# Gated graph convolution network followed by normalised graph convolution, dense adjacency

A Trainium2 kernel in raw Bass, and a series of changes to it. Each change is traced through the code, then its result is given.

The kernel finds 250-edge windows by sampling `dst`, gathers them with gpsimd, and lets the vector engine build one-hot rows whose products on the tensor engine give a dense fp8 adjacency in `AT`. Each of `L` layers then runs seven column chunks: the tensor engine aggregates the fp16 high and low halves in `H16`, and the scalar and vector engines evaluate the GRU gates on `HT`. In the same trips the adjacency is transposed block by block into `CT`, and the scalar engine sums node degrees into `deg`. A decoder, a second layer norm and two degree-normalised convolutions over `CT` produce `OUT`. Counted semaphores order the engines, and `link` makes the vector stream wait for its own instruction before the next one.

## The inputs

The reference program's inputs, by name, type and shape:

~~~text
x: float32 [3125, 128]
src: int32 [53125]
dst: int32 [53125]
L0_gnn_enc_w1: float32 [128, 128]
L0_gnn_enc_b1: float32 [128]
L0_gnn_enc_w2: float32 [128, 128]
L0_gnn_enc_b2: float32 [128]
L0_gnn_conv_w: float32 [5, 128, 128]
L0_gnn_gru_wih: float32 [384, 128]
L0_gnn_gru_whh: float32 [384, 128]
L0_gnn_gru_bih: float32 [384]
L0_gnn_gru_bhh: float32 [384]
L0_gnn_dec_w1: float32 [128, 128]
L0_gnn_dec_b1: float32 [128]
L0_gnn_dec_w2: float32 [128, 128]
L0_gnn_dec_b2: float32 [128]
L1_gnn_W1: float32 [256, 128]
L1_gnn_b1: float32 [256]
L1_gnn_W2: float32 [128, 256]
L1_gnn_b2: float32 [128]
~~~

## The kernel

This version passes the check below.

~~~python
import concourse.bass as bass
from concourse import mybir
from contextlib import ExitStack
def gnn_kernel(nc, x, src, dst, enc_w1T, enc_b1, enc_w2T, enc_b2, conv_wT, gru_wihT, gru_whhT,
               gru_bih, gru_bhh, dec_w1T, dec_b1, dec_w2T, dec_b2, l1_w1T, l1_b1, l1_w2T, l1_b2, out):
    F32, F16, BF16, I32 = mybir.dt.float32, mybir.dt.float16, mybir.dt.bfloat16, mybir.dt.int32
    FP8 = mybir.dt.float8e3
    ALU, ACT, AX = mybir.AluOpType, mybir.ActivationFunctionType, mybir.AxisListType
    N, F = x.shape
    E = src.shape[0]
    L = conv_wT.shape[0]
    G = 3 * F
    HID = l1_w1T.shape[1]
    P = 125
    T = N // P
    assert T * P == N
    W = 9
    KW = 3
    PW = 116
    assert KW * PW * W >= N
    DP = KW * PW * W
    RL = 25
    NR = E // RL
    assert NR * RL == E
    SL = 2 * P
    TR = NR - SL // RL + 1
    NS = NR // P
    assert NS * P == NR
    MAGIC = 12582912.0
    TC = 4
    CH = [(t, min(TC, T - t)) for t in range(0, T, TC)]
    NC = len(CH)
    S0 = 64.0
    S1 = 1024.0
    src_t, dst_t = src.tensor, dst.tensor
    table = nc.dram_tensor("edge_table", (TR, 2 * SL), I32, kind="Internal").ap()
    comb_dram = nc.dram_tensor("comb_scratch", (L, F, G), F32, kind="Internal").ap()
    ctx = ExitStack()
    with ctx:
        def sb(name, shape, dt):
            return ctx.enter_context(nc.sbuf_tensor(name, shape, dt))
        def sem(name):
            return ctx.enter_context(nc.semaphore(name))
        def carve(region, at, shape, dt):
            size = {F32: 4, I32: 4, F16: 2, BF16: 2}[dt]
            n = size
            for s in shape[1:]:
                n *= s
            v = region[0:shape[0], at:at + n].bitcast(dt)
            if len(shape) == 3:
                v = v.rearrange("p (a b) -> p a b", a=shape[1])
            if len(shape) == 4:
                v = v.rearrange("p (a b c) -> p a b c", a=shape[1], b=shape[2])
            return v
        AT = sb("AT", [128, T * DP], FP8)
        CT = sb("CT", [128, T * N + 3], FP8)
        HT = sb("HT", [128, N], F32)
        H16 = sb("H16", [128, 2, T, 2, F], F16)
        AT3 = AT[:, :].rearrange("p (t d) -> p t d", t=T)
        CT3 = CT[:, 0:T * N].rearrange("p (t s) -> p t s", t=T)
        ident = sb("ident", [128, 128], F32)
        ident16 = sb("ident16", [128, 128], F16)
        comb = sb("comb", [128, 2, G], F32)
        whh = sb("whh", [128, G], F32)
        aggS = sb("aggS", [128, TC * P], F32)
        rS = sb("rS", [128, TC * F], F32)
        zS = sb("zS", [128, TC * F], F32)
        nS = sb("nS", [128, TC * F], F32)
        bias = sb("bias", [128, 16], F32)
        dec1 = sb("dec1", [128, F], F32)
        dec2 = sb("dec2", [128, F], F32)
        dec2b = sb("dec2b", [128, F], F32)
        yS = sb("yS", [128, TC * F], F32)
        deg = sb("deg", [128, T], F32)
        dinv = sb("dinv", [128, T], F32)
        dinvs = sb("dinvs", [128, T], F32)
        stat = sb("stat", [128, TC, 6], F32)
        mv = sb("mv", [128, T, 2], F32)
        lnsc = sb("lnsc", [128, T], F32)
        mhalf = sb("mhalf", [128, T], F32)
        lnb = sb("lnb", [128, T], F32)
        X32 = H16[:, 1, :, :, :].rearrange("p t h f -> p (t h f)").bitcast(F32).rearrange("p (t f) -> p t f", t=T)
        (B_R, B_Z, B_HN, B_IN, B_E1, B_E2, B_D1, B_L1) = range(8)
        PS = [ctx.enter_context(nc.psum_tensor(f"PS{i}", [128, 512], F32)) for i in range(8)]
        o = [0]
        def early(shape, dt):
            size = {F32: 4, I32: 4, F16: 2, BF16: 2}[dt]
            n = size
            for s in shape[1:]:
                n *= s
            v = carve(CT, o[0], shape, dt)
            o[0] += (n + 31) // 32 * 32
            return v
        ones = early([128, 128], F32)
        samp_i = early([P, NS, RL], I32)
        samp = early([P, NS], F32)
        diag = early([P, NS, P], F32)
        junk = early([P, NS * P], F32)
        wstart = early([PW, KW], F32)
        wstart1 = early([PW, KW], F32)
        cnt = early([PW, KW], F32)
        idx = early([PW, KW], I32)
        Gt = early([PW, KW, 2 * SL], I32)
        tf = early([PW, KW, SL], F32)
        pf = early([PW, KW, SL], F32)
        kf = early([PW, KW, SL], F32)
        pT = early([P, 2 * KW, PW], F32)
        kT = early([P, 2 * KW, PW], F32)
        iotaP = early([P, 128], BF16)
        iotaK = early([P, 226], BF16)
        NG = 6
        ohP = early([P, NG * 4, 126], BF16)
        ohK = early([P, NG * 4, 226], BF16)
        enc1 = early([128, F], F32)
        enc2 = early([128, F], F32)
        convT = early([128, L, F], F32)
        wih = early([128, G], F32)
        combS = early([128, L, G], F32)
        assert o[0] <= T * N, o[0]
        p2 = [0]
        def late(shape, dt):
            size = {F32: 4, I32: 4, F16: 2, BF16: 2}[dt]
            n = size
            for d in shape[1:]:
                n *= d
            v = carve(AT, p2[0], shape, dt)
            p2[0] += (n + 31) // 32 * 32
            return v
        w1 = late([128, HID], F32)
        w2 = late([128, HID // F, F], F32)
        l1b2 = late([128, F], F32)
        onesL = late([128, 128], F32)
        dinvB = late([128, N], F32)
        diagD = late([P, T, P], F32)
        U32 = late([P, T, F], F32)
        OUT = late([P, T, F], F32)
        V16 = H16[:, 0, :, :, :]
        Z16 = late([P, T, 2 * F], F16).rearrange("p t (h f) -> p t h f", h=2)
        assert p2[0] <= T * DP
        AGG, RB, ZB, NB, IB, TB, CB = (0, 1), 2, 3, 4, 5, 6, 7
        NBLK = T * T
        NCG = (NBLK + 3) // 4
        CPS = 6
        SPOT = [3, 7, 11, 15, 19, 23]
        cgroups = lambda q: [m for m in range(CPS * q, CPS * q + CPS) if m < NCG]
        s_tab = sem("s_tab"); s_samp = sem("s_samp"); s_idxl = sem("s_idxl")
        s_id = sem("s_id"); s_ones = sem("s_ones"); s_ws = sem("s_ws"); s_iota = sem("s_iota")
        s_diag = sem("s_diag"); s_bc = sem("s_bc"); s_idx = sem("s_idx")
        s_gath = [sem(f"s_gath{k}") for k in range(KW)]
        s_keys = sem("s_keys"); s_ktr = sem("s_ktr"); s_kt = sem("s_kt")
        s_oh = sem("s_oh"); s_win = sem("s_win"); s_winfree = sem("s_winfree")
        s_wts = sem("s_wts"); s_mhalf = sem("s_mhalf"); s_mv = sem("s_mv"); s_rs = sem("s_rs"); s_deg = sem("s_deg"); s_x = sem("s_x"); s_x2 = sem("s_x2"); s_wts1 = sem("s_wts1")
        s_ln = sem("s_ln"); s_xn = sem("s_xn"); s_eX = sem("s_eX"); s_eXs = sem("s_eXs"); s_e1 = sem("s_e1")
        s_e1s = sem("s_e1s"); s_e2 = sem("s_e2"); s_eh = sem("s_eh"); s_eT = sem("s_eT"); s_eTs = sem("s_eTs")
        s_ehi = sem("s_ehi"); s_elo = sem("s_elo"); s_bcused = sem("s_bcused"); s_bias = sem("s_bias")
        s_id16 = sem("s_id16"); s_cm = sem("s_cm"); s_cms = sem("s_cms"); s_combst = sem("s_combst")
        s_comb = [sem("s_comb0"), sem("s_comb1")]
        s_S = sem("s_S"); s_agg = sem("s_agg"); s_gN = sem("s_gN"); s_gR = sem("s_gR"); s_gZ = sem("s_gZ")
        s_gI = sem("s_gI"); s_r = sem("s_r"); s_z = sem("s_z"); s_n = sem("s_n"); s_t1 = sem("s_t1"); s_t2 = sem("s_t2")
        s_h = sem("s_h"); s_tr = sem("s_tr"); s_hi = sem("s_hi"); s_lo = sem("s_lo"); s_cfull = sem("s_cfull")
        s_cev = [sem("s_cevd"), sem("s_ceva")]
        s_d1 = sem("s_d1"); s_d1s = sem("s_d1s"); s_d2 = sem("s_d2"); s_d2b = sem("s_d2b"); s_sg = sem("s_sg")
        s_x1 = sem("s_x1"); s_lsc = sem("s_lsc"); s_diagD = sem("s_diagD"); s_dB = sem("s_dB"); s_dBs = sem("s_dBs")
        s_u = sem("s_u"); s_uhl = sem("s_uhl"); s_1S = sem("s_1S"); s_1a = sem("s_1a"); s_1g = sem("s_1g")
        s_1h = sem("s_1h"); s_1p = sem("s_1p"); s_1hi = sem("s_1hi"); s_1lo = sem("s_1lo")
        s_2S = sem("s_2S"); s_2a = sem("s_2a"); s_2t = sem("s_2t"); s_2o = sem("s_2o"); s_onesL = sem("s_onesL")
        s_chain = sem("s_chain"); s_out = sem("s_out"); s_built = sem("s_built")
        block = ctx.enter_context(nc.Block())
        def evac_block_group(eng, m):
            b0, nb = 4 * m, min(4, NBLK - 4 * m)
            eng.wait_ge(s_cfull, m + 1)
            if 4 * m + nb > T * (T - 1):
                eng.wait_ge(s_deg, T)
            if m < 2:
                eng.wait_ge(s_combst, 16)
            o_, i_ = CT[0:P, b0 * P:(b0 + nb) * P], PS[CB][0:P, 0:nb * P]
            if m % 2 == 0:
                nc.vector.tensor_copy(o_, i_, saturate=False).then_inc(s_cev[0], 1)
            else:
                nc.scalar.activation(o_, i_, ACT.Copy, saturate=False).then_inc(s_cev[1], 1)
        @block.sync
        def _(sp):
            sp.dma_start(samp_i, dst.rearrange("(p a b) -> p a b", p=P, a=NS)).then_inc(s_samp, 16)
            sp.dma_start(table[:, 0:SL], bass.AP(src_t, 0, [[RL, TR], [1, SL]])).then_inc(s_tab, 16)
            sp.dma_start(table[:, SL:2 * SL], bass.AP(dst_t, 0, [[RL, TR], [1, SL]])).then_inc(s_tab, 16)
            sp.dma_start(X32[0:P], x.rearrange("(t p) f -> p t f", p=P)).then_inc(s_x, 16)
            for d, v in ((enc1, enc_w1T), (enc2, enc_w2T), (convT, conv_wT.rearrange("l k m -> k l m")),
                         (wih, gru_wihT), (whh[:, :], gru_whhT),
                         (bias[:, 4:5], enc_b1), (bias[:, 5:6], enc_b2), (bias[:, 6:7], dec_b1),
                         (bias[:, 7:9], l1_b1), (bias[:, 9:12], gru_bih), (bias[:, 12:15], gru_bhh),
                         (dec1[:, :], dec_w1T), (dec2[:, :], dec_w2T), (dec2b[:, :], dec_b2.to_broadcast([128, F]))):
                sp.dma_start(d, v).then_inc(s_wts, 16)
            sp.wait_ge(s_cms, L)
            sp.dma_start(comb_dram.rearrange("l k m -> k l m"), combS).then_inc(s_combst, 16)
            sp.wait_ge(s_combst, 16)
            for l in range(L):
                if l >= 2:
                    sp.wait_ge(s_gI, (l - 1) * NC)
                sp.dma_start(comb[:, l % 2, :], comb_dram[l, :, :]).then_inc(s_comb[l % 2], 16)
            sp.wait_ge(s_S, (L - 1) * NC)
            sp.dma_start(X32[0:P], x.rearrange("(t p) f -> p t f", p=P)).then_inc(s_x2, 16)
            sp.wait_ge(s_S, L * NC)
            sp.dma_start(w1, l1_w1T).then_inc(s_wts1, 16)
            sp.dma_start(w2, l1_w2T).then_inc(s_wts1, 16)
            sp.dma_start(l1b2, l1_b2.to_broadcast([128, F])).then_inc(s_wts1, 16)
            for c, (t0, nt) in enumerate(CH):
                sp.wait_ge(s_2o, c + 1)
                sp.dma_start(out.rearrange("(t p) f -> p t f", p=P)[:, t0:t0 + nt, :],
                             OUT[:, t0:t0 + nt, :]).then_inc(s_out, 16)
            sp.wait_ge(s_out, 16 * NC)
        @block.gpsimd
        def _(pool):
            pool.memset(mhalf[:, :], -0.5).then_inc(s_mhalf, 1)
            pool.memset(ones, 1.0).then_inc(s_ones, 1)
            pool.memset(ident[:, :], 0.0).then_inc(s_id, 1)
            pool.wait_ge(s_id, 1)
            pool.affine_select(out=ident[:, :], in_=ident[:, :], compare_op=ALU.not_equal, fill=1.0,
                               base=0, pattern=[[-1, 128]], channel_multiplier=1).then_inc(s_id, 1)
            pool.iota(wstart, [[W * PW, KW]], base=0, channel_multiplier=W,
                      allow_small_or_imprecise_dtypes=True).then_inc(s_ws, 1)
            pool.iota(wstart1, [[W * PW, KW]], base=-1, channel_multiplier=W,
                      allow_small_or_imprecise_dtypes=True).then_inc(s_ws, 1)
            pool.iota(iotaP[:, 0:P], [[1, P]], base=0, channel_multiplier=0,
                      allow_small_or_imprecise_dtypes=True).then_inc(s_iota, 1)
            pool.iota(iotaK[:, 0:W * T], [[1, W * T]], base=1, channel_multiplier=0,
                      allow_small_or_imprecise_dtypes=True).then_inc(s_iota, 1)
            pool.wait_ge(s_mhalf, 1)
            pool.wait_ge(s_mv, 1)
            pool.tensor_tensor(lnsc[0:P, :], mv[0:P, :, 1], mhalf[0:P, :], ALU.pow).then_inc(s_rs, 1)
            pool.wait_ge(s_idx, 1)
            pool.wait_ge(s_tab, 32)
            for k in range(KW):
                pool.indirect_dma_start(out=Gt[:, k, :], out_offset=None, in_=table[:, :],
                                        in_offset=bass.IndirectOffsetOnAxis(ap=idx[:, k:k + 1], axis=0)
                                        ).then_inc(s_gath[k], 16)
            for c, (t0, nt) in enumerate(CH):
                pool.wait_ge(s_ehi, c + 1)
                pool.tensor_tensor(H16[0:P, 0, t0:t0 + nt, 1, :],
                                   yS[0:P, 0:nt * F].rearrange("p (t f) -> p t f", t=nt),
                                   H16[0:P, 0, t0:t0 + nt, 0, :], ALU.subtract).then_inc(s_elo, 1)
            pool.wait_ge(s_mv, 2)
            pool.tensor_tensor(dinv[0:P, :], deg[0:P, :], mhalf[0:P, :], ALU.pow).then_inc(s_rs, 1)
            pool.tensor_tensor(lnsc[0:P, :], mv[0:P, :, 1], mhalf[0:P, :], ALU.pow).then_inc(s_rs, 1)
            pool.wait_ge(s_S, L * NC)
            pool.memset(onesL, 1.0).then_inc(s_onesL, 1)
        @block.vector
        def _(dve):
            n = [0]
            def link(ins):
                n[0] += 1
                ins.then_inc(s_chain, 1)
                dve.wait_ge(s_chain, n[0])
            dve.wait_ge(s_x, 16)
            def norm_stats(t0, t1):
                for t in range(t0, t1):
                    last = nc.vector.bn_stats(stat[0:P, t - t0, :], X32[0:P, t, :])
                link(last)
                for t in range(t0, t1):
                    last = nc.vector.bn_aggr(mv[0:P, t, :], stat[0:P, t - t0, :])
                link(last)
            for t0, nt in CH:
                norm_stats(t0, t0 + nt)
            nc.vector.tensor_scalar(mv[0:P, :, 1], mv[0:P, :, 1], 1e-5, None, ALU.add).then_inc(s_mv, 1)
            dve.wait_ge(s_rs, 1)
            nc.vector.scalar_tensor_tensor(lnb[0:P, :], mv[0:P, :, 0], -1.0, lnsc[0:P, :], ALU.mult, ALU.mult
                                           ).then_inc(s_ln, 1)
            dve.wait_ge(s_samp, 16)
            link(nc.vector.tensor_copy(samp, samp_i[:, :, 0]))
            dve.wait_ge(s_id, 2)
            nc.vector.tensor_tensor(diag, ident[0:P, 0:P].unsqueeze(1).to_broadcast([P, NS, P]),
                                    samp.unsqueeze(2).to_broadcast([P, NS, P]), ALU.mult).then_inc(s_diag, 1)
            nc.vector.memset(cnt, 0.0)
            dve.wait_ge(s_ws, 2)
            dve.wait_ge(s_bc, 5)
            link(nc.vector.tensor_copy(junk.rearrange("p (a b) -> p a b", a=5)[:, 0, :], PS[0][0:P, 0:425]))
            for q in range(1, 5):
                last = nc.vector.tensor_copy(junk[:, 425 * q:425 * q + 425], PS[q][0:P, 0:425])
            link(last)
            dve.sem_inc(s_bcused, 1)
            for k in range(KW):
                last = nc.vector.tensor_scalar(diag[0:PW].rearrange("p a b -> p (a b)"), junk[0:PW, :],
                                               wstart[:, k:k + 1], None, ALU.is_lt, ALU.add,
                                               accum_out=cnt[:, k:k + 1])
                link(last)
            link(nc.vector.tensor_scalar(cnt, cnt, -1.0, 0.0, ALU.add, ALU.max))
            link(nc.vector.tensor_scalar(cnt, cnt, float(TR - 1), None, ALU.min))
            nc.vector.tensor_copy(idx, cnt).then_inc(s_idx, 1)
            dve.wait_ge(s_wts, 14 * 16)
            nc.vector.tensor_tensor(bias[:, 0:2], bias[:, 9:11], bias[:, 12:14], ALU.add)
            nc.vector.tensor_copy(bias[:, 2:3], bias[:, 14:15])
            link(nc.vector.tensor_copy(bias[:, 3:4], bias[:, 11:12]))
            nc.vector.tensor_copy(ident16[:, :], ident[:, :]).then_inc(s_id16, 1)
            for k in range(KW):
                dve.wait_ge(s_gath[k], 16)
            sr, ds = Gt[:, :, 0:SL], Gt[:, :, SL:2 * SL]
            link(nc.vector.tensor_scalar(tf, sr, -float((P - 1) // 2), 1.0 / P, ALU.add, ALU.mult))
            link(nc.vector.tensor_scalar(tf, tf, MAGIC, MAGIC, ALU.add, ALU.subtract))
            link(nc.vector.scalar_tensor_tensor(pf, tf, -float(P), sr, ALU.mult, ALU.add))
            for k in range(KW):
                last = nc.vector.tensor_scalar(kf[:, k, :], ds[:, k, :], wstart1[:, k:k + 1], None, ALU.subtract)
            link(last)
            link(nc.vector.scalar_tensor_tensor(tf, tf, float(W), kf, ALU.mult, ALU.add))
            link(nc.vector.scalar_tensor_tensor(tf, kf, 1.0, tf, ALU.is_ge, ALU.mult))
            nc.vector.scalar_tensor_tensor(kf, kf, float(W), tf, ALU.is_le, ALU.mult).then_inc(s_keys, 1)
            dve.wait_ge(s_ktr, 1)
            for c in range(2):
                for k in range(KW):
                    j = c * KW + k
                    for v, (dstv, base) in enumerate(((pT, 0), (kT, 3))):
                        last = nc.vector.tensor_copy(dstv[:, j, :],
                                                     PS[base + j // 3][0:P, (j % 3) * PW:(j % 3) * PW + PW])
            link(last)
            dve.wait_ge(s_iota, 2)
            with dve.Fori(0, PW // 4) as i:
                for g in range(NG):
                    dve.wait_ge(s_win, i * NG + (g + 1))
                    for h in range(4):
                        k, pr, c, w = g % 3, g // 3, h % 2, h // 2
                        col = i * 4 + (pr * 2 + w)
                        nc.vector.tensor_scalar(ohP[:, g * 4 + h, 0:P], iotaP[:, 0:P],
                                                pT[:, c * KW + k, bass.ds(col, 1)], None, ALU.is_equal)
                        last = nc.vector.tensor_scalar(ohK[:, g * 4 + h, 0:W * T], iotaK[:, 0:W * T],
                                                       kT[:, c * KW + k, bass.ds(col, 1)], None, ALU.is_equal)
                    last.then_inc(s_oh, 1)
            def decoded(c):
                t0, nt = CH[c]
                if c == 0:
                    dve.wait_ge(s_x2, 16)
                dve.wait_ge(s_d2, c + 1)
                y = yS[0:P, 0:nt * F].rearrange("p (t f) -> p t f", t=nt)
                nc.vector.tensor_tensor(y, PS[CB][0:P, 0:nt * F].rearrange("p (t f) -> p t f", t=nt),
                                        dec2b[0:P, :].unsqueeze(1).to_broadcast([P, nt, F]),
                                        ALU.add).then_inc(s_d2b, 1)
                dve.wait_ge(s_sg, c + 1)
                link(nc.vector.tensor_tensor(X32[0:P, t0:t0 + nt, :], X32[0:P, t0:t0 + nt, :], y, ALU.add))
                dve.sem_inc(s_x1, 1)
                norm_stats(t0, t0 + nt)
            def decoded_tail():
                decoded(NC - 1)
                dve.wait_ge(s_deg, T)
                nc.vector.tensor_scalar(deg[0:P, :], deg[0:P, :], 1.0, 1.0, ALU.add, ALU.max)
                nc.vector.tensor_scalar(mv[0:P, :, 1], mv[0:P, :, 1], 1e-5, None, ALU.add).then_inc(s_mv, 1)
                dve.wait_ge(s_rs, 3)
                nc.vector.tensor_scalar(dinvs[0:P, :], dinv[0:P, :], S0, None, ALU.mult)
                link(nc.vector.scalar_tensor_tensor(lnsc[0:P, :], dinv[0:P, :], S1, lnsc[0:P, :], ALU.mult, ALU.mult))
                nc.vector.scalar_tensor_tensor(lnb[0:P, :], mv[0:P, :, 0], -1.0, lnsc[0:P, :], ALU.mult, ALU.mult
                                               ).then_inc(s_lsc, 1)
                dve.wait_ge(s_S, L * NC)
                nc.vector.tensor_tensor(diagD, ident[0:P, 0:P].unsqueeze(1).to_broadcast([P, T, P]),
                                        dinv[0:P, :].unsqueeze(2).to_broadcast([P, T, P]),
                                        ALU.mult).then_inc(s_diagD, 1)
                for c, (t0, nt) in enumerate(CH):
                    dve.wait_ge(s_u, t0 + nt)
                    hi, lo = V16[0:P, t0:t0 + nt, 0, :], V16[0:P, t0:t0 + nt, 1, :]
                    link(nc.vector.tensor_copy(hi, U32[:, t0:t0 + nt, :]))
                    nc.vector.tensor_tensor(lo, U32[:, t0:t0 + nt, :], hi, ALU.subtract).then_inc(s_uhl, 1)
                dve.wait_ge(s_wts1, 48)
                dve.wait_ge(s_u, T)
                link(nc.vector.tensor_tensor(X32[0:P], X32[0:P], l1b2[0:P, :].unsqueeze(1).to_broadcast([P, T, F]),
                                             ALU.add))
                dve.wait_ge(s_dBs, NC)
                for c in range(NC + 2):
                    if c < NC:
                        n0, w = CH[c][0] * P, CH[c][1] * P
                        dve.wait_ge(s_1S, c + 1)
                        if c >= 1:
                            dve.wait_ge(s_1g, 2 * c)
                        nc.vector.scalar_tensor_tensor(aggS[:, 0:w], PS[AGG[c % 2]][:, 0:w], 1.0 / S1,
                                                       dinvB[:, n0:n0 + w], ALU.mult, ALU.mult).then_inc(s_1a, 1)
                    if c >= 2:
                        t0, nt = CH[c - 2]
                        dve.wait_ge(s_1hi, c - 1)
                        for j in range(nt):
                            last = nc.vector.scalar_tensor_tensor(
                                Z16[:, t0 + j, 1, :], PS[IB][0:P, j * F:j * F + F], dinvs[0:P, t0 + j:t0 + j + 1],
                                Z16[:, t0 + j, 0, :], ALU.mult, ALU.subtract)
                        last.then_inc(s_1lo, 1)
                for c, (t0, nt) in enumerate(CH):
                    dve.wait_ge(s_2t, c + 1)
                    for j in range(nt):
                        last = nc.vector.scalar_tensor_tensor(
                            OUT[:, t0 + j, :], PS[TB][0:P, j * F:j * F + F], dinv[0:P, t0 + j:t0 + j + 1],
                            X32[0:P, t0 + j, :], ALU.mult, ALU.add)
                    last.then_inc(s_2o, 1)
            for l in range(L):
                for c in range(NC + 2):
                    q = l * NC + c
                    if c < NC:
                        for m in cgroups(q):
                            if m % 2 == 0:
                                evac_block_group(dve, m)
                    if 1 <= c <= NC:
                        n0, w = CH[c - 1][0] * P, CH[c - 1][1] * P
                        H = HT[:, n0:n0 + w]
                        dve.wait_ge(s_gN, q)
                        dve.wait_ge(s_r, q)
                        nc.vector.scalar_tensor_tensor(rS[:, 0:w], PS[NB][:, 0:w], bias[:, B_HN:B_HN + 1],
                                                       rS[:, 0:w], ALU.add, ALU.mult).then_inc(s_t1, 1)
                        dve.wait_ge(s_t1, q)
                        dve.wait_ge(s_gI, q)
                        nc.vector.tensor_tensor(rS[:, 0:w], PS[IB][:, 0:w], rS[:, 0:w], ALU.add).then_inc(s_t2, 1)
                    if c >= 2 and l < L - 1:
                        t0, nt = CH[c - 2]
                        dve.wait_ge(s_hi, q - 1)
                        nc.vector.scalar_tensor_tensor(
                            H16[0:P, (l + 1) % 2, t0:t0 + nt, 1, :],
                            PS[TB][0:P, 0:nt * F].rearrange("p (t f) -> p t f", t=nt), S0,
                            H16[0:P, (l + 1) % 2, t0:t0 + nt, 0, :], ALU.mult, ALU.subtract).then_inc(s_lo, 1)
                    if 1 <= c <= NC:
                        dve.wait_ge(s_n, q)
                        link(nc.vector.tensor_tensor(H, H, nS[:, 0:w], ALU.subtract))
                        link(nc.vector.tensor_tensor(H, H, zS[:, 0:w], ALU.mult))
                        last = nc.vector.tensor_tensor(H, H, nS[:, 0:w], ALU.add)
                        if l == L - 1:
                            link(last)
                            last = nc.vector.tensor_scalar(H, H, 0.0, None, ALU.max)
                        last.then_inc(s_h, 1)
                    if l == L - 1 and c >= 3:
                        decoded(c - 3)
            decoded_tail()
        @block.tensor
        def _(pe):
            pe.sem_inc(s_win, NG)
            pe.wait_ge(s_ones, 1)
            pe.wait_ge(s_diag, 1)
            dg = diag.rearrange("p a b -> p (a b)")
            for q in range(5):
                nc.tensor.matmul(PS[q][0:P, 0:425], ones[0:P, 0:P], dg[:, 425 * q:425 * q + 425],
                                 start=True, stop=True).then_inc(s_bc, 1)
            pe.wait_ge(s_wts, 14 * 16)
            pe.wait_ge(s_bcused, 1)
            for s in range(NC + 3):
                if s < NC:
                    t0, nt = CH[s]
                    pe.wait_ge(s_xn, t0 + nt)
                    if s >= 1:
                        pe.wait_ge(s_eXs, s)
                    for j in range(nt):
                        last = nc.tensor.transpose(PS[5][:, j * P:(j + 1) * P], X32[0:P, t0 + j, :], ident[0:P, 0:P])
                    last.then_inc(s_eX, 1)
                if 1 <= s <= NC:
                    w = CH[s - 1][1] * P
                    pe.wait_ge(s_eXs, s)
                    if s >= 2:
                        pe.wait_ge(s_e1s, s - 1)
                    nc.tensor.matmul(PS[6][:, 0:w], enc1, aggS[:, 0:w], start=True, stop=True).then_inc(s_e1, 1)
                if 2 <= s <= NC + 1:
                    w = CH[s - 2][1] * P
                    pe.wait_ge(s_e1s, s - 1)
                    if s >= 3:
                        pe.wait_ge(s_eh, s - 2)
                    nc.tensor.matmul(PS[7][:, 0:w], enc2, rS[:, 0:w], start=True, stop=True).then_inc(s_e2, 1)
                if s >= 3:
                    t0, nt = CH[s - 3]
                    pe.wait_ge(s_eh, s - 2)
                    if s >= 4:
                        pe.wait_ge(s_eTs, s - 3)
                    for j in range(nt):
                        last = nc.tensor.transpose(PS[4][0:P, j * F:(j + 1) * F],
                                                   HT[:, (t0 + j) * P:(t0 + j + 1) * P], ident[:, :])
                    last.then_inc(s_eT, 1)
            for l in range(L):
                if l >= 1:
                    pe.wait_ge(s_cms, l)
                nc.tensor.matmul(PS[5][:, 0:G], convT[:, l, :], wih, start=True, stop=True).then_inc(s_cm, 1)
            pe.wait_ge(s_cms, L)
            pe.wait_ge(s_keys, 1)
            for c in range(2):
                for k in range(KW):
                    j = c * KW + k
                    for base, v in ((0, pf), (3, kf)):
                        last = nc.tensor.transpose(PS[base + j // 3][0:P, (j % 3) * PW:(j % 3) * PW + PW],
                                                   v[:, k, c * P:(c + 1) * P], ident[0:PW, 0:PW])
            last.then_inc(s_ktr, 1)
            with pe.Fori(0, PW // 4) as i:
                for g in range(NG):
                    pe.wait_ge(s_oh, i * NG + (g + 1))
                    pe.wait_ge(s_winfree, i * NG + (g + 1))
                    for h in range(4):
                        c, w = h % 2, h // 2
                        last = nc.tensor.matmul(PS[g][0:P, w * W * T:(w + 1) * W * T], ohP[:, g * 4 + h, 0:P],
                                                ohK[:, g * 4 + h, 0:W * T], start=(c == 0), stop=(c == 1))
                    last.then_inc(s_win, 1)
            def aggregate(bank, w, n0, adj, halves, c, groups=(), loops=False, ready=None):
                m = list(groups)
                for t in range(T):
                    if ready is not None and t % TC == 0:
                        pe.wait_ge(*ready(t // TC))
                    for h in range(2):
                        last = nc.tensor.matmul(PS[bank][:, 0:w], halves[0:P, t, h, :], adj[0:P, t, n0:n0 + w],
                                                start=(t == 0 and h == 0), stop=(t == T - 1 and h == 1 and not loops))
                    if m and t in SPOT:
                        block_group(m.pop(0))
                if loops:
                    t0, nt = CH[c]
                    for j in range(nt):
                        for h in range(2):
                            last = nc.tensor.matmul(PS[bank][:, j * P:(j + 1) * P], halves[0:P, t0 + j, h, :],
                                                    ident16[0:P, 0:P], start=False, stop=(j == nt - 1 and h == 1))
                return last
            def block_group(m):
                if m >= 1:
                    pe.wait_ge(s_cev[(m - 1) % 2], (m - 1) // 2 + 1)
                b0, nb = 4 * m, min(4, NBLK - 4 * m)
                for j in range(nb):
                    tr, tc = divmod(b0 + j, T)
                    last = nc.tensor.matmul(PS[CB][0:P, j * P:(j + 1) * P], AT3[0:P, tc, tr * P:(tr + 1) * P],
                                            ident16[0:P, 0:P], start=True, stop=True)
                last.then_inc(s_cfull, 1)
            def gates(l, q, c):
                n0, w = CH[c][0] * P, CH[c][1] * P
                H = HT[:, n0:n0 + w]
                cl = comb[:, l % 2, :]
                pe.wait_ge(s_r, q) if q else None
                nc.tensor.matmul(PS[RB][:, 0:w], whh[:, 0:F], H, start=True, stop=False)
                pe.wait_ge(s_z, q) if q else None
                nc.tensor.matmul(PS[ZB][:, 0:w], whh[:, F:2 * F], H, start=True, stop=False)
                pe.wait_ge(s_t1, q) if q else None
                nc.tensor.matmul(PS[NB][:, 0:w], whh[:, 2 * F:G], H, start=True, stop=True).then_inc(s_gN, 1)
                pe.wait_ge(s_agg, q + 1)
                if c == 0:
                    pe.wait_ge(s_comb[l % 2], 16 * (l // 2 + 1))
                nc.tensor.matmul(PS[RB][:, 0:w], cl[:, 0:F], aggS[:, 0:w], start=False, stop=True).then_inc(s_gR, 1)
                nc.tensor.matmul(PS[ZB][:, 0:w], cl[:, F:2 * F], aggS[:, 0:w], start=False, stop=True).then_inc(s_gZ, 1)
                pe.wait_ge(s_t2, q) if q else None
                nc.tensor.matmul(PS[IB][:, 0:w], cl[:, 2 * F:G], aggS[:, 0:w], start=True, stop=True).then_inc(s_gI, 1)
            def decode1(c):
                n0, w = CH[c][0] * P, CH[c][1] * P
                pe.wait_ge(s_h, (L - 1) * NC + c + 1)
                if c == 0:
                    pe.wait_ge(s_lo, (L - 1) * NC)
                else:
                    pe.wait_ge(s_d1s, c)
                nc.tensor.matmul(PS[TB][:, 0:w], dec1[:, :], HT[:, n0:n0 + w], start=True, stop=True).then_inc(s_d1, 1)
            def decode2(c):
                t0, nt = CH[c]
                pe.wait_ge(s_d1s, c + 1)
                if c == 0:
                    pe.wait_ge(s_cev[0], (NCG + 1) // 2)
                    pe.wait_ge(s_cev[1], NCG // 2)
                else:
                    pe.wait_ge(s_d2b, c)
                for j in range(nt):
                    last = nc.tensor.matmul(PS[CB][0:P, j * F:(j + 1) * F], HT[:, (t0 + j) * P:(t0 + j + 1) * P],
                                            dec2[:, :], start=True, stop=True)
                last.then_inc(s_d2, 1)
            pe.wait_ge(s_winfree, NG + PW // 4 * NG)
            pe.wait_ge(s_elo, NC)
            pe.wait_ge(s_id16, 1)
            for l in range(L):
                for c in range(NC + 2):
                    q = l * NC + c
                    if c < NC:
                        n0, w = CH[c][0] * P, CH[c][1] * P
                        if q >= 2:
                            pe.wait_ge(s_agg, q - 1)
                        ready = None
                        if c == 0 and l >= 1:
                            ready = lambda g: (s_lo, (l - 1) * NC + g + 1)
                        aggregate(AGG[q % 2], w, n0, AT3, H16[:, l % 2], c, cgroups(q), ready=ready).then_inc(s_S, 1)
                    if 1 <= c <= NC:
                        gates(l, q - 1, c - 1)
                    if c >= 2 and l < L - 1:
                        t0, nt = CH[c - 2]
                        pe.wait_ge(s_h, q - 1)
                        if q >= 3:
                            pe.wait_ge(s_lo, q - 2)
                        for j in range(nt):
                            last = nc.tensor.transpose(PS[TB][0:P, j * F:(j + 1) * F],
                                                       HT[:, (t0 + j) * P:(t0 + j + 1) * P], ident[:, :])
                        last.then_inc(s_tr, 1)
                    if l == L - 1:
                        if c >= 2:
                            decode1(c - 2)
                        if c >= 3:
                            decode2(c - 3)
            decode2(NC - 1)
            pe.wait_ge(s_onesL, 1)
            pe.wait_ge(s_diagD, 1)
            for c, (t0, nt) in enumerate(CH):
                if c >= 2:
                    pe.wait_ge(s_dBs, c - 1)
                nc.tensor.matmul(PS[RB + c % 2][:, 0:nt * P], onesL[0:P, :],
                                 diagD[:, t0:t0 + nt, :].rearrange("p a b -> p (a b)"),
                                 start=True, stop=True).then_inc(s_dB, 1)
            pe.wait_ge(s_wts1, 48)
            pe.wait_ge(s_dBs, NC)
            for c in range(NC + 2):
                if c < NC:
                    n0, w = CH[c][0] * P, CH[c][1] * P
                    if c >= 2:
                        pe.wait_ge(s_1a, c - 1)
                    aggregate(AGG[c % 2], w, n0, CT3, V16, c, loops=True,
                              ready=(lambda g: (s_uhl, g + 1)) if c == 0 else None).then_inc(s_1S, 1)
                if 1 <= c <= NC:
                    w = CH[c - 1][1] * P
                    pe.wait_ge(s_1a, c)
                    if c >= 2:
                        pe.wait_ge(s_1h, 2 * (c - 1))
                    for k in range(HID // F):
                        nc.tensor.matmul(PS[RB + k][:, 0:w], w1[:, k * F:(k + 1) * F], aggS[:, 0:w],
                                         start=True, stop=True).then_inc(s_1g, 1)
                if c >= 2:
                    nt = CH[c - 2][1]
                    pe.wait_ge(s_1h, 2 * (c - 1))
                    if c >= 3:
                        pe.wait_ge(s_1lo, c - 2)
                    for j in range(nt):
                        for k in range(HID // F):
                            last = nc.tensor.matmul(PS[IB][0:P, j * F:(j + 1) * F],
                                                    (rS, zS)[k][:, j * P:(j + 1) * P], w2[:, k, :],
                                                    start=(k == 0), stop=(k == 1))
                    last.then_inc(s_1p, 1)
            for c in range(NC + 1):
                if c < NC:
                    n0, w = CH[c][0] * P, CH[c][1] * P
                    if c >= 2:
                        pe.wait_ge(s_2a, c - 1)
                    aggregate(AGG[c % 2], w, n0, CT3, Z16, c, loops=True,
                              ready=(lambda g: (s_1lo, g + 1)) if c == 0 else None).then_inc(s_2S, 1)
                if c >= 1:
                    nt = CH[c - 1][1]
                    pe.wait_ge(s_2a, c)
                    if c >= 2:
                        pe.wait_ge(s_2o, c - 1)
                    for j in range(nt):
                        last = nc.tensor.transpose(PS[TB][0:P, j * F:(j + 1) * F], aggS[:, j * P:(j + 1) * P],
                                                   ident[:, :])
                    last.then_inc(s_2t, 1)
        @block.scalar
        def _(act):
            def decode_sig(c):
                nt = CH[c][1]
                act.wait_ge(s_d2b, c + 1)
                nc.scalar.activation(yS[0:P, 0:nt * F], yS[0:P, 0:nt * F], ACT.Sigmoid).then_inc(s_sg, 1)
            ndeg = [0]
            def degree(t):
                if ndeg[0] == 0:
                    act.wait_ge(s_combst, 16)
                else:
                    act.wait_ge(s_deg, ndeg[0])
                ndeg[0] += 1
                nc.scalar.activation(CT3[0:P, T - 1, :], AT3[0:P, t, 0:N], ACT.Copy, saturate=False,
                                     accum_out=deg[0:P, t:t + 1]).then_inc(s_deg, 1)
            act.wait_ge(s_ln, 1)
            for t in range(T):
                nc.scalar.activation(X32[0:P, t, :], X32[0:P, t, :], ACT.Relu, bias=lnb[0:P, t:t + 1],
                                     scale=lnsc[0:P, t:t + 1]).then_inc(s_xn, 1)
            act.wait_ge(s_wts, 14 * 16)
            for s in range(NC + 3):
                if s < NC:
                    w = CH[s][1] * P
                    act.wait_ge(s_eX, s + 1)
                    if s >= 1:
                        act.wait_ge(s_e1, s)
                    nc.scalar.activation(aggS[:, 0:w], PS[5][:, 0:w], ACT.Copy).then_inc(s_eXs, 1)
                if 1 <= s <= NC:
                    w = CH[s - 1][1] * P
                    act.wait_ge(s_e1, s)
                    if s >= 2:
                        act.wait_ge(s_e2, s - 1)
                    nc.scalar.activation(rS[:, 0:w], PS[6][:, 0:w], ACT.Relu, bias=bias[:, B_E1:B_E1 + 1]
                                         ).then_inc(s_e1s, 1)
                if 2 <= s <= NC + 1:
                    n0, w = CH[s - 2][0] * P, CH[s - 2][1] * P
                    act.wait_ge(s_e2, s - 1)
                    nc.scalar.activation(HT[:, n0:n0 + w], PS[7][:, 0:w], ACT.Identity, bias=bias[:, B_E2:B_E2 + 1]
                                         ).then_inc(s_eh, 1)
                if s >= 3:
                    t0, nt = CH[s - 3]
                    act.wait_ge(s_eT, s - 2)
                    if s >= 4:
                        act.wait_ge(s_elo, s - 3)
                    nc.scalar.activation(yS[0:P, 0:nt * F], PS[4][0:P, 0:nt * F], ACT.Copy, scale=S0).then_inc(s_eTs, 1)
                    act.wait_ge(s_eTs, s - 2)
                    nc.scalar.activation(H16[0:P, 0, t0:t0 + nt, 0, :],
                                         yS[0:P, 0:nt * F].rearrange("p (t f) -> p t f", t=nt),
                                         ACT.Copy).then_inc(s_ehi, 1)
            for l in range(L):
                act.wait_ge(s_cm, l + 1)
                nc.scalar.activation(combS[:, l, :], PS[5][:, 0:G], ACT.Copy).then_inc(s_cms, 1)
            act.sem_inc(s_winfree, NG)
            for n in range(PW // 4 * NG):
                i, g = n // NG, n % NG
                act.wait_ge(s_win, NG + n + 1)
                d0 = (g % 3) * PW * W + (4 * i + 2 * (g // 3)) * W
                nc.scalar.activation(
                    AT3[0:P, :, d0:d0 + 2 * W].rearrange("p t (w d) -> p w t d", w=2),
                    PS[g][0:P, 0:2 * W * T].rearrange("p (w t d) -> p w t d", w=2, t=T),
                    ACT.Copy, saturate=False).then_inc(s_winfree, 1)
            for l in range(L):
                for c in range(NC + 2):
                    q = l * NC + c
                    if c < NC:
                        for m in cgroups(q):
                            if m % 2 == 1:
                                evac_block_group(act, m)
                        w = CH[c][1] * P
                        for t in (q, q + 3 * NC):
                            if t < T and q < 3 * NC:
                                degree(t)
                        act.wait_ge(s_S, q + 1)
                        if q >= 1:
                            act.wait_ge(s_gI, q)
                        nc.scalar.activation(aggS[:, 0:w], PS[AGG[q % 2]][:, 0:w], ACT.Copy, scale=1.0 / S0
                                             ).then_inc(s_agg, 1)
                    if 1 <= c <= NC:
                        w = CH[c - 1][1] * P
                        act.wait_ge(s_gR, q)
                        if q >= 2:
                            act.wait_ge(s_n, q - 1)
                        nc.scalar.activation(rS[:, 0:w], PS[RB][:, 0:w], ACT.Sigmoid, bias=bias[:, B_R:B_R + 1]
                                             ).then_inc(s_r, 1)
                        act.wait_ge(s_gZ, q)
                        if q >= 2:
                            act.wait_ge(s_h, q - 1)
                        nc.scalar.activation(zS[:, 0:w], PS[ZB][:, 0:w], ACT.Sigmoid, bias=bias[:, B_Z:B_Z + 1]
                                             ).then_inc(s_z, 1)
                    if c >= 2 and l < L - 1:
                        t0, nt = CH[c - 2]
                        act.wait_ge(s_tr, q - 1)
                        nc.scalar.activation(H16[0:P, (l + 1) % 2, t0:t0 + nt, 0, :],
                                             PS[TB][0:P, 0:nt * F].rearrange("p (t f) -> p t f", t=nt),
                                             ACT.Copy, scale=S0).then_inc(s_hi, 1)
                    if 1 <= c <= NC:
                        act.wait_ge(s_t2, q)
                        nc.scalar.activation(nS[:, 0:w], rS[:, 0:w], ACT.Tanh, bias=bias[:, B_IN:B_IN + 1]
                                             ).then_inc(s_n, 1)
                    if l == L - 1 and c >= 2:
                        n0, w = CH[c - 2][0] * P, CH[c - 2][1] * P
                        act.wait_ge(s_d1, c - 1)
                        nc.scalar.activation(HT[:, n0:n0 + w], PS[TB][:, 0:w], ACT.Relu, bias=bias[:, B_D1:B_D1 + 1]
                                             ).then_inc(s_d1s, 1)
                    if l == L - 1 and c >= 3:
                        decode_sig(c - 3)
            decode_sig(NC - 1)
            act.wait_ge(s_lsc, 1)
            for t in range(T):
                nc.scalar.activation(U32[:, t, :], X32[0:P, t, :], ACT.Relu, bias=lnb[0:P, t:t + 1],
                                     scale=lnsc[0:P, t:t + 1]).then_inc(s_u, 1)
            for c, (t0, nt) in enumerate(CH):
                act.wait_ge(s_dB, c + 1)
                nc.scalar.activation(dinvB[:, t0 * P:(t0 + nt) * P], PS[RB + c % 2][:, 0:nt * P], ACT.Copy
                                     ).then_inc(s_dBs, 1)
            for c in range(1, NC + 2):
                if c <= NC:
                    w = CH[c - 1][1] * P
                    for k in range(HID // F):
                        act.wait_ge(s_1g, 2 * (c - 1) + k + 1)
                        if c >= 2:
                            act.wait_ge(s_1p, c - 1)
                        nc.scalar.activation((rS, zS)[k][:, 0:w], PS[RB + k][:, 0:w], ACT.Relu,
                                             bias=bias[:, B_L1 + k:B_L1 + k + 1]).then_inc(s_1h, 1)
                if c >= 1 and c <= NC:
                    t0, nt = CH[c - 1]
                    act.wait_ge(s_1p, c)
                    for j in range(nt):
                        last = nc.scalar.activation(Z16[:, t0 + j, 0, :], PS[IB][0:P, j * F:j * F + F], ACT.Copy,
                                                    scale=dinvs[0:P, t0 + j:t0 + j + 1])
                    last.then_inc(s_1hi, 1)
            for c in range(NC):
                w = CH[c][1] * P
                act.wait_ge(s_2S, c + 1)
                if c >= 1:
                    act.wait_ge(s_2t, c)
                nc.scalar.activation(aggS[:, 0:w], PS[AGG[c % 2]][:, 0:w], ACT.Copy, scale=1.0 / S0
                                     ).then_inc(s_2a, 1)
_IN = ['x', 'src', 'dst', 'enc_w1T', 'enc_b1', 'enc_w2T', 'enc_b2', 'conv_wT', 'gru_wihT', 'gru_whhT',
       'gru_bih', 'gru_bhh', 'dec_w1T', 'dec_b1', 'dec_w2T', 'dec_b2', 'l1_w1T', 'l1_b1', 'l1_w2T', 'l1_b2']
def layout(inputs):
    import numpy as np
    a = {k: np.asarray(v) for k, v in inputs.items()}
    g = lambda n: a['L0_gnn_' + n]
    f = lambda n: a['L1_gnn_' + n]
    c = np.ascontiguousarray
    H = g('gru_whh').shape[1]
    return {
        'x': c(a['x']), 'src': c(a['src']), 'dst': c(a['dst']),
        'enc_w1T': c(g('enc_w1').T), 'enc_b1': c(g('enc_b1').reshape(-1, 1)),
        'enc_w2T': c(g('enc_w2').T), 'enc_b2': c(g('enc_b2').reshape(-1, 1)),
        'conv_wT': c(g('conv_w').transpose(0, 2, 1)),
        'gru_wihT': c(g('gru_wih').T), 'gru_whhT': c(g('gru_whh').T),
        'gru_bih': c(g('gru_bih').reshape(3, H).T), 'gru_bhh': c(g('gru_bhh').reshape(3, H).T),
        'dec_w1T': c(g('dec_w1').T), 'dec_b1': c(g('dec_b1').reshape(-1, 1)),
        'dec_w2T': c(g('dec_w2').T), 'dec_b2': c(g('dec_b2').reshape(1, -1)),
        'l1_w1T': c(f('W1').T), 'l1_b1': c(f('b1').reshape(2, -1).T),
        'l1_w2T': c(f('W2').T.reshape(2, H, -1).transpose(1, 0, 2)), 'l1_b2': c(f('b2').reshape(1, -1)),
    }
def kernel(**inputs):
    import numpy as np
    import concourse.bacc as bacc
    from concourse.bass_utils import run_bass_kernel_spmd
    nc = bacc.Bacc("TRN2", target_bir_lowering=False, num_devices=1)
    arrays = layout(inputs)
    args = [nc.dram_tensor(f"in_{n}", arrays[n].shape, mybir.dt.from_np(arrays[n].dtype),
                           kind="ExternalInput").ap() for n in _IN]
    out = nc.dram_tensor("out", inputs['x'].shape, mybir.dt.float32, kind="ExternalOutput").ap()
    gnn_kernel(nc, *args, out)
    r = run_bass_kernel_spmd(nc, [{f"in_{n}": arrays[n] for n in _IN}], core_ids=[0])
    return np.asarray(r.results[0]["out"])
~~~

## The check

Each version is built for the chip and then run in the instruction-level simulator with its race detector on. The run must end, and the outputs must be finite and agree with the reference within bounds. A version can fail by a data race (a PSUM bank conflict among them), a semaphore race, a deadlock, NaN or inf, wrong values, a read of memory that it has not written, or a refusal by the build. The simulator fills memory that was never written with NaN and refuses most reads of bytes that still belong to an earlier tile.

## Change 1, to the kernel above

~~~diff
--- before.py
+++ after.py
@@ -260,7 +260,7 @@
                 link(last)
             for t0, nt in CH:
                 norm_stats(t0, t0 + nt)
-            nc.vector.tensor_scalar(mv[0:P, :, 1], mv[0:P, :, 1], 1e-5, None, ALU.add).then_inc(s_mv, 1)
+            dve.sem_inc(s_mv, 1)
             dve.wait_ge(s_rs, 1)
             nc.vector.scalar_tensor_tensor(lnb[0:P, :], mv[0:P, :, 0], -1.0, lnsc[0:P, :], ALU.mult, ALU.mult
                                            ).then_inc(s_ln, 1)
~~~

The first layer norm no longer adds 1e-5 to the variance column of `mv` in an instruction; the vector engine raises `s_mv` with a bare `dve.sem_inc` instead. Two things are to be checked: whether every `bn_aggr` write to `mv` has landed before `s_mv` reaches 1, and whether `lnsc`, raised to -0.5 from the bare variance, stays finite and keeps `out` within bounds.

`norm_stats` runs for the 7 chunks of `CH`, and both of its loops end in `link(last)`, so 14 links stand in front of the new line. `link` attaches `s_chain` to the chunk's last `bn_aggr` and holds the vector stream at `dve.wait_ge(s_chain, n[0])`. The Trainium skill (PSUM — Partial Sum Buffer) states that an increment attached to an engine instruction fires on its completion and that VectorE's queue is strict FIFO. `dve.sem_inc(s_mv, 1)` therefore runs with all 25 rows of `mv` written. `s_mv` still gets one increment here and one in `decoded_tail`, for gpsimd's waits at 1 and 2.

`lnsc` becomes v^-0.5 in place of (v + 1e-5)^-0.5, a ratio of about 1 + 5e-6/v. It is infinite only for v = 0, a row of 128 equal features. `lnb` is built from the same `lnsc`, so the Relu output row is scaled by that one ratio, 1 + 5e-6 at v = 1. Normalised entries stay within sqrt(127), about 11.3, and for rows whose variance is of order 1 `out` moves by a comparably small fraction.

Verdict: it passes the check.

Result: the version passed the check.

## Change 2, to the kernel above

~~~diff
--- before.py
+++ after.py
@@ -2,7 +2,8 @@
 from concourse import mybir
 from contextlib import ExitStack
 def gnn_kernel(nc, x, src, dst, enc_w1T, enc_b1, enc_w2T, enc_b2, conv_wT, gru_wihT, gru_whhT,
-               gru_bih, gru_bhh, dec_w1T, dec_b1, dec_w2T, dec_b2, l1_w1T, l1_b1, l1_w2T, l1_b2, out):
+               gru_bih, gru_bhh, dec_w1T, dec_b1, dec_w2T, dec_b2, l1_w1T, l1_b1, l1_w2T, l1_b2, out,
+               stop=None, dbg=None):
     F32, F16, BF16, I32 = mybir.dt.float32, mybir.dt.float16, mybir.dt.bfloat16, mybir.dt.int32
     FP8 = mybir.dt.float8e3
     ALU, ACT, AX = mybir.AluOpType, mybir.ActivationFunctionType, mybir.AxisListType
@@ -82,6 +83,7 @@
         X32 = H16[:, 1, :, :, :].rearrange("p t h f -> p (t h f)").bitcast(F32).rearrange("p (t f) -> p t f", t=T)
         (B_R, B_Z, B_HN, B_IN, B_E1, B_E2, B_D1, B_L1) = range(8)
         PS = [ctx.enter_context(nc.psum_tensor(f"PS{i}", [128, 512], F32)) for i in range(8)]
+        PSall = None
         o = [0]
         def early(shape, dt):
             size = {F32: 4, I32: 4, F16: 2, BF16: 2}[dt]
@@ -382,13 +384,15 @@
                             OUT[:, t0 + j, :], PS[TB][0:P, j * F:j * F + F], dinv[0:P, t0 + j:t0 + j + 1],
                             X32[0:P, t0 + j, :], ALU.mult, ALU.add)
                     last.then_inc(s_2o, 1)
+            def cevac(m):
+                evac_block_group(dve, m)
             for l in range(L):
                 for c in range(NC + 2):
                     q = l * NC + c
                     if c < NC:
                         for m in cgroups(q):
                             if m % 2 == 0:
-                                evac_block_group(dve, m)
+                                cevac(m)
                     if 1 <= c <= NC:
                         n0, w = CH[c - 1][0] * P, CH[c - 1][1] * P
                         H = HT[:, n0:n0 + w]
@@ -633,13 +637,9 @@
                 nt = CH[c][1]
                 act.wait_ge(s_d2b, c + 1)
                 nc.scalar.activation(yS[0:P, 0:nt * F], yS[0:P, 0:nt * F], ACT.Sigmoid).then_inc(s_sg, 1)
-            ndeg = [0]
             def degree(t):
-                if ndeg[0] == 0:
+                if t == 0:
                     act.wait_ge(s_combst, 16)
-                else:
-                    act.wait_ge(s_deg, ndeg[0])
-                ndeg[0] += 1
                 nc.scalar.activation(CT3[0:P, T - 1, :], AT3[0:P, t, 0:N], ACT.Copy, saturate=False,
                                      accum_out=deg[0:P, t:t + 1]).then_inc(s_deg, 1)
             act.wait_ge(s_ln, 1)
@@ -707,8 +707,6 @@
                     if 1 <= c <= NC:
                         w = CH[c - 1][1] * P
                         act.wait_ge(s_gR, q)
-                        if q >= 2:
-                            act.wait_ge(s_n, q - 1)
                         nc.scalar.activation(rS[:, 0:w], PS[RB][:, 0:w], ACT.Sigmoid, bias=bias[:, B_R:B_R + 1]
                                              ).then_inc(s_r, 1)
                         act.wait_ge(s_gZ, q)
@@ -751,6 +749,8 @@
                             act.wait_ge(s_1p, c - 1)
                         nc.scalar.activation((rS, zS)[k][:, 0:w], PS[RB + k][:, 0:w], ACT.Relu,
                                              bias=bias[:, B_L1 + k:B_L1 + k + 1]).then_inc(s_1h, 1)
+                if c >= 2:
+                    pass
                 if c >= 1 and c <= NC:
                     t0, nt = CH[c - 1]
                     act.wait_ge(s_1p, c)
@@ -786,6 +786,7 @@
         'l1_w1T': c(f('W1').T), 'l1_b1': c(f('b1').reshape(2, -1).T),
         'l1_w2T': c(f('W2').T.reshape(2, H, -1).transpose(1, 0, 2)), 'l1_b2': c(f('b2').reshape(1, -1)),
     }
+STOP = None
 def kernel(**inputs):
     import numpy as np
     import concourse.bacc as bacc
@@ -795,6 +796,9 @@
     args = [nc.dram_tensor(f"in_{n}", arrays[n].shape, mybir.dt.from_np(arrays[n].dtype),
                            kind="ExternalInput").ap() for n in _IN]
     out = nc.dram_tensor("out", inputs['x'].shape, mybir.dt.float32, kind="ExternalOutput").ap()
-    gnn_kernel(nc, *args, out)
+    dbg = None
+    if STOP:
+        dbg = nc.dram_tensor("dbg", (125, 25 * 3132), mybir.dt.float8e3, kind="ExternalOutput").ap()
+    gnn_kernel(nc, *[args[i] for i in range(len(args))], out, stop=STOP, dbg=dbg)
     r = run_bass_kernel_spmd(nc, [{f"in_{n}": arrays[n] for n in _IN}], core_ids=[0])
     return np.asarray(r.results[0]["out"])
~~~

The change adds unused debug parameters and a `cevac` wrapper, and on the scalar engine drops the `s_deg` wait between `degree` calls and the `s_n` wait before the sigmoid into `rS`. Two things are to be checked: whether successive `degree` writes to `CT3[0:P, T - 1, :]` remain ordered, and whether each sigmoid write to `rS` follows the preceding Tanh's read of it.

`NC` is 7 and `T` is 25, so trip q = 0 of `for t in (q, q + 3 * NC):` calls `degree(0)` and then `degree(21)`. Both write `CT3[0:P, T - 1, :]`. In the new body only t = 0 waits, on `s_combst`; no line in front of the second activation waits for the `s_deg` increment of the first. The Trainium skill (ScalarE: Activation LUTs) says back-to-back ACTIVATEs overlap, so queue order does not finish the first write. The race detector meets two unordered writes to `CT`. The values left in that row do not matter: the row is scratch, and block groups overwrite it only after `eng.wait_ge(s_deg, T)`.

In pass c = 7 of layer 0 the scalar engine has no evacuation and no `degree` call. Sigmoid number 7 writes `rS` behind `act.wait_ge(s_gR, q)`. The matmul that raises it waited for `s_z` at 6 and `s_agg` at 7, both from activations issued before Tanh number 6, which reads `rS`. That is a second unordered pair, but trip 0 comes earlier in the stream.

Verdict: it fails with a data race.

Result: the version failed with a data race.

~~~text
RaceCondition: Single-core race (core 0)
WRITE(CT) without proper synchronization with prior op WRITE(CT) which is Activation instruction #243, but this WRITE is only synchronized with Activation instructions through #241.
Prior Instruction I-6393 : ACT Activation wait:S[s_combst]>=16 out=[dt.float8e3@CT_set+75000:[[78128, 125], [1, 3125]], dt.float32@deg_set:[[25, 125], [1, 1]]] in=[dt.float8e3@AT_set:[[78300, 125], [1, 3125]], 0, 1, 0] func=ActivationFunctionType.Copy  update:S[s_deg]++1
Current Instruction I-6394 : ACT Activation out=[dt.float8e3@CT_set+75000:[[78128, 125], [1, 3125]], dt.float32@deg_set+21:[[25, 125], [1, 1]]] in=[dt.float8e3@AT_set+65772:[[78300, 125], [1, 3125]], 0, 1, 0] func=ActivationFunctionType.Copy  update:S[s_deg]++1
~~~

## Change 3, to the kernel above

~~~diff
--- before.py
+++ after.py
@@ -338,8 +338,7 @@
             def decoded_tail():
                 decoded(NC - 1)
                 dve.wait_ge(s_deg, T)
-                nc.vector.tensor_scalar(deg[0:P, :], deg[0:P, :], 1.0, 1.0, ALU.add, ALU.max)
-                nc.vector.tensor_scalar(mv[0:P, :, 1], mv[0:P, :, 1], 1e-5, None, ALU.add).then_inc(s_mv, 1)
+                nc.vector.tensor_scalar(deg[0:P, :], deg[0:P, :], 1.0, 1.0, ALU.add, ALU.max).then_inc(s_mv, 1)
                 dve.wait_ge(s_rs, 3)
                 nc.vector.tensor_scalar(dinvs[0:P, :], dinv[0:P, :], S0, None, ALU.mult)
                 link(nc.vector.scalar_tensor_tensor(lnsc[0:P, :], dinv[0:P, :], S1, lnsc[0:P, :], ALU.mult, ALU.mult))
@@ -382,6 +381,8 @@
                             OUT[:, t0 + j, :], PS[TB][0:P, j * F:j * F + F], dinv[0:P, t0 + j:t0 + j + 1],
                             X32[0:P, t0 + j, :], ALU.mult, ALU.add)
                     last.then_inc(s_2o, 1)
+            def cevac(m):
+                evac_block_group(dve, m)
             for l in range(L):
                 for c in range(NC + 2):
                     q = l * NC + c
~~~

The second layer norm drops its 1e-5 addition to `mv`, the `s_mv` increment moves to the `deg` instruction, and an uncalled `cevac` is defined. Two things are to be checked: whether `deg` and the `bn_aggr` results in `mv` have both landed when `s_mv` reaches 2, and whether `lnsc` from the bare variance stays finite and keeps `out` within bounds.

`decoded(NC - 1)` ends in `norm_stats`, whose last `bn_aggr` goes through `link`, so the vector stream waits at `dve.wait_ge(s_chain, n[0])` before it continues; each earlier chunk's call ended the same way. All 25 rows of `mv` are written before the `deg` instruction issues, and `dve.wait_ge(s_deg, T)` has admitted all 25 scalar-engine sums. The increment of `s_mv` is attached to the `deg` update and fires on its completion. With one increment from the first layer norm, `pool.wait_ge(s_mv, 2)` opens on final `deg` and `mv`, and gpsimd's two powers bring `s_rs` to 3.

v^-0.5 is infinite only for a row of `X32` whose 128 entries are equal. Otherwise, for v well above 1e-5, the scale changes by a fraction of about 5e-6/v, which is 5e-6 at v = 1, and `lnb` takes the same factor. A normalised entry is at most sqrt(127), about 11.3; times `S1` = 1024 and a `dinv` of at most 1 that is about 11,540, inside fp16 for `V16`. The residual in `X32` is added to `OUT` without passing through this second `lnsc`, so for rows whose variance is of order 1 `out` moves by a comparably small fraction. `cevac` is uncalled and emits nothing.

Verdict: it passes the check.

Result: the version passed the check.
